# A change to a kernel

A Trainium2 kernel in raw Bass. Each change is traced through the code before it is run; then its result is given, and at the end why.

## The inputs

From the reference program:

~~~python
kernel_name = 'mk_decoder_postln_d2_seqx_r4_3f0a8c'
~~~

The reference program's inputs, by name, type and shape:

~~~text
x: float32 [8, 256, 512]
ctx_1024: float32 [8, 256, 256]
fside_BxSx2_0: float32 [8, 256, 2]
mask_BxS2_bf1: bool [8, 256]
L0_attn_Wq: float32 [2048, 512]
L0_attn_Wkv: float32 [256, 512]
L0_attn_Wkvh: float32 [32, 512]
L0_attn_Wg: float32 [32, 512]
L0_attn_Wout: float32 [512, 2048]
L0_xattn_Wq: float32 [512, 512]
L0_xattn_Wkv: float32 [256, 1024]
L0_xattn_Wout: float32 [512, 512]
L0_xattn_bout: float32 [512]
L0_ffn_gate_w: float32 [8, 512]
L0_ffn_w_up: float32 [1408, 512]
L0_ffn_w_gate: float32 [1408, 512]
L0_ffn_w_down: float32 [512, 1408]
L0_ffn_up_A: float32 [8, 16, 512]
L0_ffn_up_B: float32 [8, 1408, 16]
L0_ffn_gate_A: float32 [8, 16, 512]
L0_ffn_gate_B: float32 [8, 1408, 16]
L0_ffn_down_A: float32 [8, 16, 1408]
L0_ffn_down_B: float32 [8, 512, 16]
L1_attn_Wq: float32 [512, 512]
L1_attn_Wk: float32 [512, 128]
L1_attn_Wv: float32 [512, 128]
L1_attn_Wo: float32 [512, 512]
L1_attn_bo: float32 [512]
L1_xattn_Wq: float32 [512, 2048]
L1_xattn_Wk: float32 [256, 1024]
L1_xattn_Wv: float32 [256, 1024]
L1_xattn_Wo: float32 [2048, 512]
L1_ffn_w1: float32 [2048, 512]
L1_ffn_g1: float32 [512]
L1_ffn_w2: float32 [2048, 512]
L1_ffn_g2: float32 [512]
L1_ffn_w3: float32 [512, 2048]
L1_ffn_g3: float32 [2048]
~~~

## The kernel

This version passes the check below. Parts that the changes do not touch are left out, as marked.

~~~python
from contextlib import ExitStack
import numpy as np
import concourse.bass as bass
from concourse import mybir
F32 = mybir.dt.float32
F16 = mybir.dt.float16
BF16 = mybir.dt.bfloat16
U8 = mybir.dt.uint8
U32 = mybir.dt.uint32
ALU = mybir.AluOpType
ACT = mybir.ActivationFunctionType
X_AXIS = mybir.AxisListType.X
P = 128
B = 8
# ... lines 15 to 27 left out
        self.handle = handle
# ... lines 29 to 32 left out
    handle, value = counter.count(b, n)
# ... lines 34 to 39 left out
        ins.then_inc(self.counter.handle, 1)
        self.n += 1
        after(self.eng, self.counter, self.b, self.n)
    def check(self):
        assert self.n == self.counter.per_seq, (self.n, self.counter.per_seq)
SIZE = {F32: 4, F16: 2, BF16: 2, U8: 1, U32: 4}
TOP = 229344
def place(nc, name, shape, dt, at):
    return nc.alloc_sbuf_tensor_at(name, shape, dt, offset=at)
# ... lines 49 to 54 stand in the diff
        return self
# ... lines 56 to 68 stand in the diff
        return place(self.nc, f"{self.tag}_{name}", shape, dt, here)
    def counter(self, name, per_seq):
        return Counter(self.sem(name), per_seq)
    def sem(self, name):
        self.sems.append(self.stack.enter_context(self.nc.semaphore(f"{self.tag}_{name}")))
        return self.sems[-1]
def three(pe, out, a_hi, a_lo, b_hi, b_lo, first, last):
    pe.matmul(out, a_hi, b_hi, start=first, stop=False, skip_group_check=True)
    pe.matmul(out, a_hi, b_lo, start=False, stop=False, skip_group_check=True)
    return pe.matmul(out, a_lo, b_hi, start=False, stop=last, skip_group_check=True)
def load_and_split(nc, sc, G, pieces):
    flat = []
    for src, hi, lo in pieces:
# ... lines 82 to 85 left out
        for k0 in range(0, k, step):
            for c0 in range(0, n, width):
                at = (slice(None), slice(k0, min(k, k0 + step)), slice(c0, c0 + width))
                flat.append((src[at], hi[at], lo[at], p, at[1].stop - k0, width))
# ... lines 90 to 93 left out
    with nc.Block() as block:
        def staged(i, p, k, n):
            return stage[0:p, i % NSTAGE, 0:k * n].rearrange("p (k n) -> p k n", k=k)
        @block.sync
        def _(sp):
            for i, (src, hi, lo, p, k, n) in enumerate(flat):
                if i >= NSTAGE:
                    sp.wait_ge(lo_done, i - NSTAGE + 1)
                sp.dma_start(staged(i, p, k, n), src).then_inc(landed[i % NSTAGE], 16)
        @block.scalar
        def _(act):
            for i, (src, hi, lo, p, k, n) in enumerate(flat):
                act.wait_ge(landed[i % NSTAGE], 16 * (i // NSTAGE + 1))
                act.copy(hi, staged(i, p, k, n)).then_inc(hi_done, 1)
        @block.vector
        def _(dve):
            for i, (src, hi, lo, p, k, n) in enumerate(flat):
                dve.wait_ge(hi_done, i + 1)
                dve.tensor_tensor(lo, staged(i, p, k, n), hi, ALU.subtract).then_inc(lo_done, 1)
class Lasting:
    def __init__(self, nc, stack):
        self.nc, self.stack = nc, stack
    def sem(self, name):
        return self.stack.enter_context(self.nc.semaphore(name))
class Feed:
    def __init__(self, sc, name, stage, items, thr=None, mask=None, first=None):
        self.stage, self.items, self.ring, self.thr, self.mask = stage, items, stage.shape[1], thr, mask
        self.first, self.alone = first, first.shape[1] if first is not None else 0
        self.landed = [sc.sem(f"{name}_landed{i}") for i in range(self.alone + self.ring)]
        self.high_done, self.done = sc.sem(f"{name}_high"), sc.sem(f"{name}_done")
        self.masked = sc.sem(f"{name}_masked") if mask is not None else None
        self.signed = sc.sem(f"{name}_signed") if mask is not None else None
# ... lines 126 to 159 left out
    def low(self, dve, n):
        for i in range(self.low_at, self.low_at + n):
            kind, src, hi, lo = self.items[i]
            raw = self.staged(i)
            if kind == "sum":
                self.has_landed(dve, i)
                last = dve.tensor_reduce(lo, raw.rearrange("p k (a n) -> p (k a) n", n=256), X_AXIS, ALU.add,
                                         apply_absolute_value=True)
            elif kind == "split":
                dve.wait_ge(self.high_done, self.highs[i])
                last = dve.tensor_tensor(lo, raw, hi, ALU.subtract)
            elif kind == "sign":
                dve.wait_ge(self.high_done, self.highs[i])
                last = dve.scalar_tensor_tensor(hi, raw, self.thr[:, lo:lo + 1], hi, ALU.is_gt, ALU.mult)
            else:
                self.has_landed(dve, i)
                m = self.mask[:, self.masks % 2, :].rearrange("p (k n) -> p k n", k=raw.shape[1])
                dve.tensor_scalar(m, raw, self.thr[:, 3 + lo:4 + lo], None, ALU.is_lt).then_inc(self.masked, 1)
                self.masks += 1
                dve.wait_ge(self.masked, self.masks)
                last = dve.scalar_tensor_tensor(hi, raw, self.thr[:, lo:lo + 1], m, ALU.is_gt, ALU.subtract)
            last.then_inc(self.done, 1)
        self.low_at += n
def split_pieces(src, hi, lo, k, n):
    K, M = src.shape[1], src.shape[2]
    out = []
    for c in range(0, M, n):
        for k0 in range(0, K, k):
            at = (slice(None), slice(k0, k0 + k), slice(c, c + n))
            out.append(("split", src[at], hi[at], lo[at]))
# ... lines 190 to 206 left out
        at = slice(n * P, (n + 1) * P)
# ... lines 208 to 216 left out
def add_and_measure(dve, s, b, n, y, y_ready, G, steps, scale=None):
# ... lines 218 to 220 left out
    if scale is None:
# ... lines 222 to 242 left out
def attn0(nc, G, W):
    H, D = 16, 128
# ... lines 245 to 250 left out
    SPLIT_Q, TURN_P, PV, WO, NORM = 1, 2, 3, 5, 21
    FIRST, LAST = AT_X[0], (B - 1) * H + NORM + 3
    with Scope(nc, "a0", G.low) as sc:
# ... lines 254 to 309 left out
        def due(t, places, shift=0):
            out = []
            for i, at in enumerate(places):
                b, rest = divmod(t - shift - at, H)
                if rest == 0 and 0 <= b < B:
                    out.append((b, i))
            return out
        def head(t, lag):
            return t - lag if 0 <= t - lag < B * H else None
        def turns(t):
            out = [("k", b, i) for b, i in due(t, AT_K)]
            if head(t, TURN_P) is not None:
                out.append(("p", *divmod(head(t, TURN_P), H)))
            return out
        def uses(t):
            first = [] if head(t, 0) is None else [("s", *divmod(head(t, 0), H))]
# ... lines 326 to 344 left out
        with nc.Block() as block:
            @block.sync
            def _(sp):
                def fetch_x(b):
                    sp.dma_start(G.x[:, b * NT:(b + 1) * NT, :], W["x"][b].rearrange("(n p) e -> p n e", p=P))\
                        .then_inc(x_in[b], 16)
                fetch_x(0)
                own.fetch(sp, 1)
                sp.dma_start(rope_k[:, :, :, :], W["rope_k"].rearrange("a (n p) d -> p a n d", p=P)).then_inc(consts, 16)
                own.fetch(sp, 3)
                sp.dma_start(rope_q[:, :, :], W["rope_q"].rearrange("a d n -> d a n")).then_inc(consts, 16)
                tables.fetch(sp)
                own.fetch(sp, NWQ - 4)
                fetch_x(1)
                own.fetch(sp, len(own.items) - NWQ)
                for b in range(2, B):
                    fetch_x(b)
                sp.wait_ge(own.done, len(own.items))
                G.c0.feed.fetch(sp, G.c0.feed.ring)
                for b in range(B):
                    sp.wait_ge(x_in[b], 16)
                sp.wait_ge(consts, 32)
            @block.gpsimd
            def _(pool):
# ... lines 369 to 400 left out
                        .then_inc(s.rstd_ready, 1)
                for t in range(FIRST, LAST):
                    for b, j in due(t, AT_K, -1):
                        head_keys(b, j)
                    if head(t, 1) is not None:
                        weigh(head(t, 1))
                    for b, j in due(t, AT_Q, SPLIT_Q):
                        low_q(b, j)
                    for b, j in due(t, AT_Q):
# ... lines 410 to 415 stand in the diff
                    no = turn_no[key]
                    if no >= 2:
                        pe.wait_ge(s.t_lo, no - 1)
                    for out, src in blocks:
                        last = pe.transpose(out, src, G.ident[:, :])
                    last.then_inc(s.t_ready, 1)
                def turn_k(b, j):
                    no = 8 * b + j
                    pe.wait_ge(s.kh_ready, no + 1)
# ... lines 425 to 525 left out
                for t in range(FIRST, LAST):
                    if head(t, 0) is not None:
                        scores(head(t, 0))
                    for b, j in due(t, AT_K):
                        turn_k(b, j)
                    for lag in (WO + 1, WO):
                        if t % 2 == 0 and head(t, lag) is not None:
                            project(head(t, lag))
                    if head(t, TURN_P) is not None:
                        turn_p(head(t, TURN_P))
# ... lines 536 to 545 left out
                    if head(t, PV) is not None:
                        pv(head(t, PV))
            @block.scalar
            def _(act):
# ... lines 550 to 571 left out
                def hi_o(a):
                    act.wait_ge(s.o_ready, a + 1)
                    act.copy(oT[0][:, a % H, :], O[:, 0:N]).then_inc(s.o_hi, 1)
# ... lines 575 to 577 left out
                for t in range(FIRST, LAST):
# ... lines 579 to 581 left out
                    if head(t, 0) is not None:
                        expo(head(t, 0))
# ... lines 584 to 586 left out
                    if head(t, TURN_P) is not None:
                        hi_p(head(t, TURN_P))
                    for b, j in due(t, AT_Q, SPLIT_Q):
                        no = 8 * b + j
                        act.wait_ge(s.q_ready, no + 1)
                        act.copy(qT[0][:, 2 * j:2 * j + 2, :], heads2(q_rot[:, no % 2, :])).then_inc(s.q_hi, 1)
                    for b, n in due(t, AT_X):
                        ps = made(("x", b, n))
                        act.copy(xT[0][:, b % 2, :, n * P:(n + 1) * P], ps[:, :].rearrange("p (k t) -> p k t", k=KE))\
                            .then_inc(s.x_hi, 1)
# ... lines 597 to 602 stand in the diff
                            act.wait_ge(s.g_sum, b)
                        act.activation(g_abs[:, :], ps[0:2 * H, N:2 * N], ACT.Abs).then_inc(s.g_act, 1)
                        act.wait_ge(s.g_act, 3 * b + 1)
# ... lines 606 to 613 stand in the diff
                        tables.sines(act)
            @block.vector
            def _(dve):
                dve.memset(g_cum[:, 0:1], 0.0)
                chained = [0]
                def step(ins):
                    chained[0] += 1
                    ins.then_inc(s.chain, 1)
                    dve.wait_ge(s.chain, chained[0])
                def low(key, out_lo, out_hi):
                    dve.wait_ge(s.t_hi, turn_no[key] + 1)
                    dve.tensor_tensor(out_lo, turn_bank(key)[:, :].rearrange("p (k t) -> p k t", k=HC), out_hi,
                                      ALU.subtract).then_inc(s.t_lo, 1)
# ... lines 627 to 692 left out
                for t in range(FIRST, LAST):
                    if head(t, 0) is not None:
                        rowmax(head(t, 0))
                    for b, j in due(t, AT_K):
                        c, n = divmod(j, NT)
                        at = (slice(None), slice(c * HC, (c + 1) * HC), slice(n * P, (n + 1) * P))
                        low(("k", b, j), kT[1][at], kT[0][at])
                    if head(t, 1) is not None:
                        invert(head(t, 1))
# ... lines 702 to 713 left out
                    if head(t, TURN_P) is not None:
                        lo_p(head(t, TURN_P))
# ... lines 716 to 735 left out
                    if head(t, PV) is not None:
                        lo_o(head(t, PV))
                    if t in OWN:
                        own.low(dve, OWN[t])
# ... lines 740 to 793 left out
def small_attention(nc, G, W, tag, H, D, KVH, causal, from_ctx, bias_dram, at, w, low, fed=None):
    GD = 4 * D
    HB = P // GD
    QB, KB = H // HB, KVH // HB
# ... lines 798 to 801 left out
    GB = GH // HB
# ... lines 803 to 809 left out
    KH = H if HB > 1 else KVH
    by_row = not causal
    NQS = 1 if by_row else 2
    with Scope(nc, tag, low) as sc:
        wq, wkv, wo = w.wq, w.wkv, w.wo
        cT, rope, own = (w.cT, w.rope, w.feed) if from_ctx else (None, None, None)
# ... lines 816 to 819 left out
        kS = sc.sb("kS", [P, 2, KH, N], F16)
# ... lines 821 to 832 left out
        feed = Feed(sc, "feed", sc.sb("feed", [P, 4, 1024], F32), fed) if fed else None
# ... lines 834 to 845 left out
        s.zeroed, s.landed = sc.sem("zeroed"), sc.sem("bias_landed")
# ... lines 847 to 852 left out
        def pieces_at(t):
            i, slot = divmod(t, H)
            out = []
            for kind, n in (("x", 0), ("x", 1), *kv_kinds, ("q", 0), ("q", 1)):
                b, rest = divmod(t - at[f"{kind}{n}"], H)
                if rest == 0 and 0 <= b + 1 < B:
                    out.append((kind, b + 1, n))
            for j, place in enumerate(at["sk"]):
                b, rest = divmod(t - place, H)
                if rest == 0 and 0 <= b + 1 < B:
                    out.append(("sk", b + 1, j))
            for g in range(NG):
                b, rest = divmod(t - at["peak"] - g * GH, H)
                if rest == 0 and 0 <= b + 1 < B:
                    out.append(("peak", b + 1, g))
            for kind in ("o", "y"):
                for n in range(NT):
                    if at[f"{kind}{n}"] == slot and 0 <= i - 1 < B:
                        out.append((kind, i - 1, n))
            return out
        def feeds(t):
            return feed is not None and t >= 0 and t % 6 == 3 and t // 6 < len(feed.items)
        def own_pieces(t):
            return (3, 1, 1, 1, 1, 1, 1, 1)[t - FIRST] if own is not None and t - FIRST < 8 else 0
        def needs_weights(pe, kind, b):
            if own is None:
# ... lines 879 to 889 left out
        for t in range(FIRST, LAST):
            for kind, b, n in pieces_at(t):
# ... lines 892 to 894 left out
                freed.append((s.bank_act if who == "act" else s.bank_dve, freed_by[who]))
# ... lines 896 to 904 left out
        def pv_head(t):
            b, h = divmod(t - at["PV"], H)
# ... lines 907 to 918 left out
        with nc.Block() as block:
            @block.sync
            def _(sp):
                sp.dma_start(bias[:, :], bias_dram.rearrange("(a n) -> a n", a=1).broadcast_to([P, E]))\
                    .then_inc(s.landed, 16)
                if own:
                    own.fetch(sp, len(own.items) - own.fetched)
                if feed:
                    feed.fetch(sp, len(feed.items))
                def rows_to_slots(b, g):
                    j = NG * b + g
                    if j:
                        sp.wait_ge(s.row_landed, 32 * j)
                    sp.wait_ge(*is_free("peak", b, g))
                    for e in range(HB):
                        row = e * GD + 3 * D
                        sp.dma_start(qS[row:row + 1, b % 2, GB * g:GB * (g + 1), :],
                                     peak_rows[e * GB:(e + 1) * GB, j % 2, :]).then_inc(s.row_landed, 16)
                if by_row:
                    for b in range(B):
                        for g in range(NG):
                            rows_to_slots(b, g)
                if from_ctx:
                    last_read = max(use[kind, B - 1, n] for kind in ("k", "v", "q") for n in range(NT))
                    sp.wait_ge(s.bank_ready, last_read + 1)
                    G.f0.feed.fetch(sp, G.f0.feed.alone)
                sp.wait_ge(s.landed, 16)
            @block.gpsimd
            def _(pool):
                pool.memset(q_stack[:, :, :, :, 3, :], 0.0).then_inc(s.zeroed, 1)
                if by_row:
                    pool.memset(peak[:, :, :, :], 0.0).then_inc(s.zeroed, 1)
                else:
                    pool.memset(shift[:, :], -1.0 / SHIFT).then_inc(s.zeroed, 1)
                pool.memset(k_stack[:, :, :, 3, 1:D], 0.0).then_inc(s.zeroed, 1)
# ... lines 954 to 959 stand in the diff
                    c, sn = part[:, u % 2, 0, :], part[:, u % 2, 1, :]
                    pool.tensor_tensor(c, c, sn, ALU.add).then_inc(s.rot_ready, 1)
                def stack_lo(b, kind, n):
                    u = unit(b, kind, n)
                    pool.wait_ge(s.rot_hi, u + 1)
                    out, hi = (q_stack[:, b % NQS, n, :, 1, :], q_stack[:, b % NQS, n, :, 0, :]) if kind == "q" else \
                        (k_stack[:, n, :, 2, :], k_stack[:, n, :, 0, :])
                    pool.tensor_tensor(out, part[:, u % 2, 0, :].rearrange("p (h d) -> p h d", d=D), hi, ALU.subtract)\
# ... lines 968 to 973 left out
                for t in range(FIRST, LAST):
# ... lines 975 to 983 left out
                    for kind, b, n in pieces_at(t - 1):
                        if kind == "o":
                            if b:
                                pool.wait_ge(s.x_done, NT * (b - 1) + n + 1)
                            pool.tensor_tensor(G.r[:, n, :], G.x[:, b * NT + n, :], bias[:, :], ALU.add)\
                                .then_inc(s.r_biased, 1)
                    for kind, b, n in pieces_at(t - 3):
                        if kind == "y":
# ... lines 992 to 997 stand in the diff
                    K = KE if kind == "q" or not from_ctx else KSRC
                    w = wq if kind == "q" else wkv
                    cols = {"q": slice(0, E), "k": slice(0, KW), "v": slice(KW, 2 * KW), "kv": slice(0, 2 * KW)}[kind]
                    if kind in ("q", "kv"):
                        pe.wait_ge(*is_free("x", b, n))
                        a, rows = xT, slice(n * P, (n + 1) * P)
                    else:
                        a, rows = cT, slice(b * N + n * P, b * N + (n + 1) * P)
# ... lines 1006 to 1056 left out
                def k_of(h):
                    return h if HB > 1 else h * KVH // H
                def scores(b, h):
# ... lines 1060 to 1066 left out
                    for n in range(NT):
                        w = (n + 1) * P if causal else N
                        last = pe.matmul(S[:, first:first + w], qS[:, b % 2, h // HB, n * P:(n + 1) * P],
                                         kS[:, b % 2, k_of(h), 0:w], start=True, stop=not causal,
# ... lines 1071 to 1076 left out
                def scores_turned(b, h):
# ... lines 1078 to 1085 left out
                    for m in range(NT):
                        q0 = m * P if causal else 0
                        out = S[:, m * N:m * N + N - q0]
                        last = pe.matmul(out, kS[:, b % 2, k_of(h), m * P:(m + 1) * P], qS[:, b % 2, h // HB, q0:N],
# ... lines 1090 to 1112 left out
                for t in range(FIRST, LAST):
                    if (found := peak_head(t)) is not None:
# ... lines 1115 to 1117 left out
                    if (found := pv_head(t)) is not None:
                        pv(*found)
                    for kind, b, n in pieces_at(t):
# ... lines 1121 to 1123 left out
                        if kind == "sk" and b == 0 and n == 0:
                            pe.wait_ge(s.zeroed, 8 if HB > 1 else 6)
# ... lines 1126 to 1137 left out
            def move_stack(copy, b, j):
# ... lines 1139 to 1143 left out
                if HB == 1:
                    return copy(kS[:, b % 2, b0:b0 + nb, rows], src)
                out = kS[:, b % 2, HB * b0:HB * (b0 + nb), rows].rearrange("p (j e) n -> p j e n", e=HB)
                copy(out[0:GD, :, 0, :], src[0:GD])
                return copy(out[GD:P, :, 1, :], src[GD:P])
            @block.scalar
            def _(act):
# ... lines 1151 to 1172 left out
                for t in range(FIRST, LAST):
# ... lines 1174 to 1214 left out
                    if feeds(t):
                        feed.high(act, 1)
# ... lines 1217 to 1221 left out
            @block.vector
            def _(dve):
# ... lines 1224 to 1274 left out
                def low(b, kind, n):
                    bank = bank_of(kind, b, n)
                    dve.wait_ge(s.hi_done, hi_at[kind, b, n])
                    rows = slice(n * P, (n + 1) * P)
                    if kind in ("x", "o"):
                        hi, lo = xT if kind == "x" else oT
                        ins = dve.tensor_tensor(lo[:, :, rows], bank[:, :].rearrange("p (k t) -> p k t", k=KE),
                                                hi[:, :, rows], ALU.subtract)
                    elif kind == "q":
                        st = q_stack[:, b % NQS, n, :, :, :]
                        dve.memset(st[:, :, 3, 0:1], 0.0)
                        ins = dve.scalar_tensor_tensor(st[:, :, 1, :], bank[:, :].rearrange("p (h d) -> p h d", d=D),
                                                       SCALE, st[:, :, 0, :], ALU.mult, ALU.subtract)
                    elif kind == "v":
                        ins = low_value(b, n, bank[:, 0:KW])
                    else:
                        dve.wait_ge(s.v_done, NT * b + n + 1)
                        low_value(b, n, bank[:, KW:2 * KW])
                        ins = dve.tensor_tensor(k_stack[:, n, :, 2, :], bank[:, 0:KW].rearrange("p (h d) -> p h d", d=D),
                                                k_stack[:, n, :, 0, :], ALU.subtract)
                    ins.then_inc(s.bank_dve, 1)
# ... lines 1296 to 1310 left out
                    dve.wait_ge(s.r_biased, NT * b + n + 1)
                    dve.tensor_tensor(G.r[:, n, :], bank_of("y", b, n)[:, :], G.r[:, n, :], ALU.add)\
                        .then_inc(s.bank_dve, 1)
                    dve.wait_ge(*is_free("y", b, n))
                    step(dve.bn_stats(G.stats[:, n, :], G.r[:, n, :]))
                    dve.memset(G.junk[:, :], 0.0)
                    step(dve.bn_aggr(G.mv[:, n, :], G.stats[:, n, :]))
                    dve.tensor_scalar(G.ve[:, n:n + 1], G.mv[:, n, 1:2], EPS, None, ALU.add).then_inc(s.var_ready, 1)
                def normalize(b, n):
# ... lines 1320 to 1329 stand in the diff
                    if own_pieces(t):
                        own.low(dve, own_pieces(t))
                    for kind, b, n in pieces_at(t - 1):
                        if kind in ("x", "o", "v", "kv") or (kind == "q" and not from_ctx):
                            low(b, kind, n)
                        elif kind in ("q", "k"):
                            rotate_parts(b, kind, n)
                        elif kind == "sk" and frees_bank(kind, n) == "dve":
                            if from_ctx and b == 0 and n == 0:
                                dve.wait_ge(s.zeroed, 8 if HB > 1 else 6)
# ... lines 1340 to 1347 left out
                    if (found := peak_head(t)) is not None:
# ... lines 1349 to 1352 left out
                    if (found := pv_head(t - 1)) is not None and found[1] % GH == GH - 1:
# ... lines 1354 to 1357 left out
                    if feeds(t):
                        feed.low(dve, 1)
def xattn0(nc, G, W):
    small_attention(nc, G, W, "c0", 32, 16, 32, False, True, W["L0_xattn_bout"],
                    {"k0": -11, "x0": -10, "x1": -9, "k1": -8, "q0": -5, "q1": -2, "o0": 10, "o1": 12, "v0": 14,
                     "v1": 17, "y0": 16, "y1": 19, "sk": [1, 3, 5, 7, 9, 11, 13, 15], "S": 17,
                     "peak": 26, "PV": 7}, G.c0, G.c0.end)
def attn1(nc, G, W):
# ... lines 1366 to 1369 left out
    small_attention(nc, G, W, "a1", 16, 32, 4, True, False, W["L1_attn_bo"],
                    {"x0": 0, "x1": 0, "kv0": 2, "kv1": 5, "q0": 4, "q1": 8, "o0": 9, "o1": 11, "y0": 13,
                     "y1": 15, "sk": [5, 6, 7, 9, 9, 9], "S": 10, "peak": 14, "PV": 7}, G.a1, G.low, fed)
def ffn0(nc, G, W):
# ... lines 1374 to 1378 left out
    with Scope(nc, "f0", G.f0.end) as sc:
# ... lines 1380 to 1382 left out
        zm, own, known = G.f0.zm, G.f0.feed, G.f0.known
# ... lines 1384 to 1408 left out
        feed = Feed(sc, "feed", G.f0.later,
# ... lines 1410 to 1449 left out
        with nc.Block() as block:
            @block.sync
            def _(sp):
                sp.dma_start(expert_of[:, :], W["expert_of"]).then_inc(consts, 16)
                sp.dma_start(row_pick[:, :, :], W["row_pick"]).then_inc(consts, 16)
                own.fetch(sp, len(own.items) - own.fetched)
                sp.wait_ge(own.done, own.alone)
                feed.fetch(sp, len(feed.items))
                sp.wait_ge(consts, 32)
            @block.gpsimd
            def _(pool):
                for b in range(B):
                    steps = Steps(pool, s.pool_chain, b)
                    after(pool, s.act_a_ready, b, 1)
                    after(pool, s.mask_ready, b, 1)
                    m = mask[:, 0:1, :].broadcast_to([P, 2, N])
                    pool.tensor_tensor(am[:, 0, :, :], act_a[:, :, :], m, ALU.mult)
                    steps.done(pool.tensor_tensor(a_part[0][:, 0, :, :], act_a[:, :, :], m, ALU.mult))
                    pool.tensor_tensor(a_part[1][:, 0, :, :], am[:, 0, :, :], a_part[0][:, 0, :, :], ALU.subtract)\
                        .then_inc(s.a_split0.handle, 1)
                    after(pool, s.c_ready, b, 1)
                    for t in range(TH_):
                        r = t % 2
                        after(pool, s.ch_lo, b, t - 1)
                        after(pool, s.h0, b, t + 1)
                        pool.tensor_tensor(ch[:, r, 0, :], h[:, 0, r, :], c[:, 0, :], ALU.mult)
                        after(pool, s.h1, b, t + 1)
                        steps.done(pool.tensor_tensor(ch[:, r, 1, :], h[:, 1, r, :], c[:, 1, :], ALU.mult))
                        pool.tensor_tensor(ch[:, r, 2, :], ch[:, r, 0, :], ch[:, r, 1, :], ALU.add)\
                            .then_inc(s.ch_ready.handle, 1)
                        if t == 0 and b:
                            for n in range(NT):
                                rstd_on_pool(pool, s, b - 1, n, G)
# ... lines 1483 to 1488 stand in the diff
                    if b == 0 and key in known:
                        pe.wait_ge(own.done, known[key])
                def low_rank_down(b):
                    after(pe, s.z_parts, b, 1)
                    has_weights(b, "dB")
                    for n in range(NT):
                        at = slice(n * P, (n + 1) * P)
                        three(pe, Y[n][:, :], zs[0][:, at], zs[1][:, at], dB[0][:, 0, :], dB[1][:, 0, :], False, True)\
# ... lines 1497 to 1593 left out
            @block.scalar
            def _(act):
                own.high(act, 2)
                x_high(act, 0, s, xT, G.psS)
                own.high(act, 6)
                for b in range(B):
                    after(act, s.a_ready, b, 1)
                    act.copy(act_a[:, :, :], G.psP[1][:, :].rearrange("p (u n) -> p u n", u=2))\
                        .then_inc(s.act_a_ready.handle, 1)
                    after(act, s.wneg_ready, b, 1)
                    act.activation(wexp[:, :], G.psO[0][0:2, 0:N], ACT.Exp, bias=wneg[:, :], accum_out=wsum[:, :])\
                        .then_inc(s.wexp_ready.handle, 1)
                    if b == 0:
                        own.high(act, 5)
                    for i in range(TH_ + 2):
                        if i < TH_:
                            after(act, s.base_ready, b, i + 1)
                            after(act, s.h0, b, i - 1)
                            act.activation(sil[:, 0, i % 2, :], U[i % NU][:, 0:N], ACT.Silu)\
                                .then_inc(s.sil0.handle, 1)
                        if 1 <= i <= TH_:
                            t = i - 1
                            after(act, s.delta_ready, b, t + 1)
                            after(act, s.h1, b, t - 1)
                            act.activation(sil[:, 1, t % 2, :], U[t % NU][:, 0:N], ACT.Silu)\
                                .then_inc(s.sil1.handle, 1)
                        if i == 1:
                            after(act, s.c_wide, b, 1)
                            act.copy(c[:, :, :], G.psO[1][:, :].rearrange("p (j n) -> p j n", j=2))\
                                .then_inc(s.c_ready.handle, 1)
                        if i >= 2:
                            t = i - 2
                            after(act, s.ch_ready, b, t + 1)
                            after(act, s.down_done, b, t - 1)
                            act.copy(chs[0][:, t % 2, :, :], ch[:, t % 2, :, :]).then_inc(s.ch_hi.handle, 1)
                        if b == 0:
                            own.high(act, OWN[i])
                    if 1 <= b <= len(feed.items):
                        feed.high(act, 1)
                    x_high(act, b + 1, s, xT, G.psS)
            @block.vector
            def _(dve):
# ... lines 1636 to 1649 left out
                own.low(dve, 2)
                x_low(dve, 0, s, xT, G.psS)
                own.low(dve, 2)
                for b in range(B):
# ... lines 1654 to 1667 left out
                    if b == 0:
                        own.low(dve, 2)
# ... lines 1670 to 1675 left out
                    if b == 0:
                        own.low(dve, 2)
# ... lines 1678 to 1691 left out
                    if b == 0:
                        own.low(dve, 5)
                    for i in range(TH_ + 2):
# ... lines 1695 to 1709 left out
                        if b == 0:
                            own.low(dve, OWN[i])
# ... lines 1712 to 1716 left out
                    if 1 <= b <= len(feed.items):
                        feed.low(dve, 1)
# ... lines 1719 to 1730 left out
def xattn1(nc, G, W):
    H, KVH, D = 16, 8, 128
    NS, NPB = 2, 3
    SCALE = float(1.0 / np.sqrt(np.float32(D)))
    with Scope(nc, "c1", G.low, G.c1_at) as sc:
# ... lines 1736 to 1757 left out
        up = Scope(nc, "c1", G.a1_at)
# ... lines 1759 to 1762 left out
        for i, d in enumerate(drams):
            for j in range(8):
                k, c = divmod(j, 2) if i < 2 else (j, 0)
                src = d[:, k:k + 1, c * 1024:(c + 1) * 1024] if i < 2 else d[:, 2 * j:2 * j + 2, :]
                fed.append(("sum", src, None, part[:, i, 4 * j:4 * j + 4]))
        for c in range(4):
            for i in range(2):
                for k in (0, 2):
                    at = (slice(None), slice(k, k + 2), slice(c * E, (c + 1) * E))
                    fed.append((("sign", "signs")[len(fed) % 2], drams[i][at], G.w12[i][at], i))
        feed = Feed(sc, "feed", up.sb("feed", [P, 3, 1024], F32), fed, G.thr, larger)
        NSUM = 24
        SIGNS = [0] * 2 + [1] * H + [0]
# ... lines 1776 to 1803 left out
        with nc.Block() as block:
            @block.sync
            def _(sp):
                sp.dma_start(seen_rows8[:, :], W["seen"].rearrange("(a b) n -> a (b n)", a=1).broadcast_to([P, B * N]))\
                    .then_inc(landed, 16)
                sp.dma_start(seen_col8[:, :], W["seen_cols"]).then_inc(landed, 16)
                feed.fetch(sp, len(feed.items))
                after(sp, s.pr_ready, B - 1, NPR)
                for i in range(2):
                    sp.dma_start(G.g12[:, i, :], W[f"L1_ffn_g{i + 1}"].rearrange("(a n) -> a n", a=1).broadcast_to([P, E]))\
                        .then_inc(gain_landed, 16)
                sp.dma_start(G.g3[:, :], W["L1_ffn_g3"].rearrange("(a n) -> a n", a=1).broadcast_to([P, 4 * E]))\
                    .then_inc(gain_landed, 16)
                sp.wait_ge(landed, 32)
                sp.wait_ge(gain_landed, 48)
            @block.gpsimd
            def _(pool):
                pool.wait_ge(masks_ready, 1)
                def see(b):
                    after(pool, s.pr_lo, b, 0)
# ... lines 1824 to 1832 stand in the diff
                            inv[:, h % NPB, :].rearrange("p (n a) -> p n a", a=1).broadcast_to([P, NT, N]),
# ... lines 1834 to 1839 stand in the diff
                    after(pe, s.t_lo, b, g - 1)
                    for out, src in blocks:
                        last = pe.transpose(out, src, G.ident[:, :])
                    last.then_inc(s.t_ready.handle, 1)
                def scores(b, h):
                    after(pe, s.pr_lo, b, Q0 + h // 2 + 1)
                    if h >= NS:
                        after(pe, s.m_ready, b, h - NS + 1)
                    S, hk = SB[h % NS], h // 2
# ... lines 1849 to 1854 left out
                for b in range(B):
# ... lines 1856 to 1905 left out
                    def project(h):
                        after(pe, s.o_lo, b, h + 1)
                        if b == 0 and h % 2 == 0:
                            pe.wait_ge(feed.done, h // 2 + 1)
# ... lines 1910 to 1927 left out
            @block.scalar
            def _(act):
# ... lines 1930 to 1937 left out
                for b in range(B):
                    after(act, s.seen_ready, b, 1)
                    for i in range(NPR):
# ... lines 1941 to 1952 left out
                        if b == 0 and i % 2:
                            feed.high(act, 1)
                        if i == Q0 + 4 or i == Q0 + 6:
                            expo(b, (i - Q0 - 4) // 2)
                    if b == 1:
                        feed.high(act, NSUM)
# ... lines 1959 to 1964 left out
                    def hi_o(h):
                        after(act, s.o_ready, b, h + 1)
                        act.copy(oT[0][:, h, :], G.psO[h % 2][:, 0:N]).then_inc(s.o_hi.handle, 1)
                    for i in range(2, H + 3):
# ... lines 1969 to 1972 left out
                        if i >= 3:
                            hi_o(i - 3)
                        if b == B - 1:
                            feed.high(act, SIGNS[i])
# ... lines 1977 to 1980 left out
            @block.vector
            def _(dve):
# ... lines 1983 to 2024 left out
                for b in range(B):
                    after(dve, s.seen_ready, b, 1)
                    for i in range(NPR):
# ... lines 2028 to 2051 left out
                        if b == 0 and i % 2:
                            feed.low(dve, 1)
# ... lines 2054 to 2060 left out
                        after(dve, s.t_hi, b, h + 1)
                        dve.tensor_tensor(pT[1][:, h % 2, :, :], G.psT[h % 2][:, :].rearrange("p (m n) -> p m n", m=NT),
                                          pT[0][:, h % 2, :, :], ALU.subtract).then_inc(s.t_lo.handle, 1)
                    def lo_o(h):
                        after(dve, s.o_hi, b, h + 1)
                        dve.tensor_tensor(oT[1][:, h, :], G.psO[h % 2][:, 0:N], oT[0][:, h, :], ALU.subtract)\
                            .then_inc(s.o_lo.handle, 1)
                    for i in range(2, H + 3):
                        if i < H:
# ... lines 2070 to 2083 stand in the diff
                            last = dve.tensor_reduce(total[:, i:i + 1], part[:, i, :], X_AXIS, ALU.add)
                        last.then_inc(w_step, 3)
                        made[0] += 3
                    x_low(dve, b + 1, s, xT, G.psS)
                    add_x(b)
                for n in range(NT):
                    measure(B - 1, n)
                dve.wait_ge(logs_done, 1)
# ... lines 2092 to 2095 left out
def ffn1(nc, G, W):
    HID = 2048
    NCH = HID // E
    KH = HID // P
    T = B * NT
    ROUND = float(1.5 * 2 ** 23)
    with Scope(nc, "f1", G.low, G.c1_at) as sc:
        w12, w3, g12, g3, c127 = G.w12, G.w3, G.g12, G.g3, G.c127
        up = Scope(nc, "f1", G.a1_at)
        w3_dram = kt_view(W["L1_ffn_w3T"])
        fed = [(("sign", "signs")[j % 2], w3_dram[:, 2 * j:2 * j + 2, :], w3[:, 2 * j:2 * j + 2, :], 2) for j in range(8)]
        feed = Feed(sc, "feed", up.sb("feed", [P, 4, 1024], F32), fed, G.thr, up.sb("larger", [P, 2, 1024], F16))
# ... lines 2108 to 2142 left out
        with nc.Block() as block:
            @block.sync
            def _(sp):
                feed.fetch(sp, len(fed))
                for b in range(B):
                    sp.wait_ge(s.x_done, NT * (b + 1))
                    sp.dma_start(G.out[:, b * NT:(b + 1) * NT, :], G.x[:, b * NT:(b + 1) * NT, :]).then_inc(out_done, 16)
                sp.wait_ge(out_done, 16 * B)
            @block.gpsimd
            def _(pool):
# ... lines 2153 to 2186 left out
                        pool.tensor_scalar(G.x[:, t, :], G.r[:, n, :], G.mv[:, n, 0:1], G.rstd[:, n:n + 1],
                                           ALU.subtract, ALU.mult).then_inc(s.x_done, 1)
                weigh_x(0)
                for t in range(T + 4):
                    weigh_h(t - 1, 0)
                    rms_x(t)
                    rms_h(t - 2)
                    weigh_h(t - 1, 1)
                    weigh_x(t + 1)
# ... lines 2196 to 2201 stand in the diff
                    if 0 <= t < T:
                        pe.wait_ge(s.xr_ready, t + 1)
                        if t:
                            pe.wait_ge(s.xq_ready, t)
                        bank = XT[:, :].bitcast(F16)
                        for k in range(2 * KE):
                            last = pe.transpose(bank[:, k * P:(k + 1) * P],
                                                xr[:, t % 2, k // KE, (k % KE) * P:(k % KE + 1) * P], G.ident_h[:, :])
                        last.then_inc(s.xt_ready, 1)
# ... lines 2211 to 2233 left out
                def down(t):
                    if 0 <= t < T:
                        if t:
                            pe.wait_ge(s.y_read, t)
                        else:
                            pe.wait_ge(feed.done, len(fed))
# ... lines 2240 to 2253 left out
            @block.scalar
            def _(act):
# ... lines 2256 to 2309 left out
                for t in range(T + 4):
# ... lines 2311 to 2319 left out
                    if 1 <= t <= 3:
                        feed.high(act, (0, 3, 3, 2)[t])
            @block.vector
            def _(dve):
# ... lines 2324 to 2410 left out
                for t in range(T + 4):
# ... lines 2412 to 2425 left out
                    if 1 <= t <= 3:
                        feed.low(dve, (0, 3, 3, 2)[t])
# ... lines 2428 to 2430 left out
    seen = a["mask_BxS2_bf1"].view(np.uint8)
# ... lines 2432 to 2450 left out
def plan_c0(nc, G, W, lasting):
    c0 = G.c0 = Names()
    sc = Scope(nc, "c0", G.low)
# ... lines 2454 to 2459 left out
    at = TOP - 4096
# ... lines 2461 to 2466 left out
    c0.feed = Feed(lasting, "c0_own", ring, wkv[:1] + cT[:1] + wq + wkv[1:] + cT[1:] + wo)
def plan_f0(nc, G, W, lasting, first_at, first):
    HID, TH_ = 1408, 11
    f0 = G.f0 = Names()
    sc = Scope(nc, "f0", G.low, G.a1_at)
# ... lines 2472 to 2476 left out
    f0.later = sc.sb("feed", [P, 3, 1024], F32)
# ... lines 2478 to 2485 left out
    def bring(key, dram, pair, rows, cols):
        at = (slice(None), rows, cols)
        items.append(("split", kt_view(W[dram])[at], pair[0][at], pair[1][at]))
# ... lines 2489 to 2516 left out
    f0.feed = Feed(lasting, "f0_own", place(nc, "f0_ring", [P, 5, 1024], F32, G.a1_at), items,
                   first=place(nc, "f0_first", [P, first, 1024], F32, first_at))
def plan(nc, G):
    G.low = -(-nc.sbuf_base // 32) * 32
    sizes = (("wq", [P, KE, E]), ("wkv", [P, KE, 2 * P]), ("wo", [P, KE, E]))
    G.a1_at = TOP - sum(2 * span(shape, F16) for _, shape in sizes)
    a1 = Scope(nc, "a1", G.a1_at)
# ... lines 2524 to 2527 left out
    c1 = Scope(nc, "c1", G.c1_at, G.a1_at)
    G.c1 = Names()
    G.c1.wq, G.c1.wk, G.c1.wv, G.c1.cT = ([c1.sb(f"{name}{i}", shape, F16) for i in range(2)] for name, shape in sizes)
    f1 = Scope(nc, "f1", G.c1_at, G.a1_at)
# ... lines 2532 to 2535 left out
def build(nc, W, out, layers=6):
    with ExitStack() as stack:
        G = Names()
        G.STAGE, G.NSTAGE = 1024, 14
        def sb(name, shape, dt):
            return stack.enter_context(nc.sbuf_tensor(name, shape, dt))
# ... lines 2542 to 2559 left out
        lasting = Lasting(nc, stack)
        plan_c0(nc, G, W, lasting)
        plan_f0(nc, G, W, lasting, G.c0.wq_at, 8)
        bank = lambda name: stack.enter_context(nc.psum_tensor(name, [P, 512], F32))
# ... lines 2564 to 2567 left out
        const_step = stack.enter_context(nc.semaphore("const_step"))
        with nc.Block() as block:
            @block.gpsimd
            def _(pool):
                pool.memset(G.ident[:, :], 0.0).then_inc(const_step, 1)
                pool.memset(G.causal[:, :], 0.0).then_inc(const_step, 1)
                pool.memset(G.ones[:, :], 1.0)
                pool.memset(G.ones_h[:, :], 1.0)
                pool.memset(G.minus_half[:, :], -0.5)
                pool.wait_ge(const_step, 2)
                pool.affine_select(out=G.ident[:, :], in_=G.ident[:, :], compare_op=ALU.not_equal, fill=1.0,
                                   base=0, pattern=[[-1, P]], channel_multiplier=1).then_inc(const_step, 1)
                pool.affine_select(out=G.causal[:, :], in_=G.causal[:, :], compare_op=ALU.is_ge, fill=MASKED,
                                   base=0, pattern=[[-1, P]], channel_multiplier=1)
                pool.wait_ge(const_step, 3)
                pool.tensor_copy(G.ident_b[:, :], G.ident[:, :])
# ... lines 2584 to 2589 stand in the diff
    from concourse.bass_utils import run_bass_kernel_spmd as run
    def rope_tables(scale):
        half = 64
        inv = 10000.0 ** (-np.arange(0, 2 * half, 2, dtype=np.float32) / np.float32(2 * half))
        ang = np.arange(N, dtype=np.float32)[:, None] * inv.astype(np.float32)[None, :]
        cos, sin = np.cos(ang), np.sin(ang)
        return (np.stack([np.concatenate([cos, cos], 1), np.concatenate([-sin, sin], 1)]) * scale).astype(np.float32)
    def by_dimension(tables):
        return np.stack([tables[0], np.roll(tables[1], 64, axis=1)]).transpose(0, 2, 1)
# ... lines 2599 to 2618 left out
~~~

## The check

Each version is built for the chip and then run in the instruction-level simulator with its race detector on. The run must end, and the outputs must be finite and agree with the reference within bounds. A version can fail by a data race, a semaphore race, a deadlock, NaN or inf, wrong values, a read of memory that it has not written, or a refusal by the build. The simulator fills memory that was never written with NaN and refuses most reads of bytes that still belong to an earlier tile.

## Change 1, to the kernel above

~~~diff
--- before.py
+++ after.py
@@ -49,6 +49,7 @@
 def span(shape, dt):
     return -(-int(np.prod(shape[1:])) * SIZE[dt] // 32) * 32
 class Scope:
+    stale = []
     def __init__(self, nc, tag, at, end=TOP):
         self.nc, self.tag, self.at, self.end, self.stack, self.sems = nc, tag, at, end, ExitStack(), []
     def __enter__(self):
@@ -56,13 +57,16 @@
     def __exit__(self, *a):
         if a[0]:
             return False
-        print("SEMS", self.tag, len(self.sems), [h.num if hasattr(h,"num") else h for h in self.sems][:3])
-        with self.nc.Block() as block:
-            @block.gpsimd
-            def _(pool):
-                for handle in self.sems:
-                    pool.sem_clear(handle)
-        self.stack.close()
+        Scope.free_stale()
+        Scope.stale.append(self)
+    def clear_stale(pool):
+        for scope in Scope.stale:
+            for handle in scope.sems:
+                pool.sem_clear(handle)
+    def free_stale():
+        for scope in Scope.stale:
+            scope.stack.close()
+        Scope.stale.clear()
     def sb(self, name, shape, dt):
         here, self.at = self.at, self.at + span(shape, dt)
         assert self.at <= self.end, (self.tag, name, self.at)
@@ -410,6 +414,7 @@
                         add_q(b, j)
                     for b, n in due(t, (NORM, NORM)):
                         rstd(b, n)
+                Scope.clear_stale(pool)
             @block.tensor
             def _(pe):
                 def turn(key, blocks):
@@ -597,6 +602,8 @@
                     for b, _ in due(t, (AT_KV,)):
                         ps = made(("kv", b, 0))[:, :].rearrange("p (n d) -> p n d", n=NT)
                         act.copy(v[0][:, b % 2, :, :], ps[:, :, D:2 * D]).then_inc(s.v_hi, 1)
+                    if head(t, PV) is not None:
+                        hi_o(head(t, PV))
                     for b, _ in due(t, (AT_GATES,)):
                         ps = made(("gates", b, 0))
                         if b:
@@ -606,8 +613,6 @@
                         act.activation(g_abs[:, :], g_abs[:, :], ACT.Exp, scale=-1.0).then_inc(s.g_act, 1)
                         act.wait_ge(s.g_act, 3 * b + 2)
                         act.activation(g_log[:, :], g_abs[:, :], ACT.Ln, bias=1.0).then_inc(s.g_act, 1)
-                    if head(t, PV) is not None:
-                        hi_o(head(t, PV))
                     if t in OWN:
                         own.high(act, OWN[t])
                     if t == AT_Q[0] + 3:
@@ -954,6 +959,10 @@
                 pool.memset(k_stack[:, :, :, 3, 0:1], SHIFT).then_inc(s.zeroed, 1)
                 pool.memset(v_ones[0][:, :, :, :, D:VW], 1.0).then_inc(s.zeroed, 1)
                 pool.memset(v_ones[1][:, :, :, :, D:VW], 0.0).then_inc(s.zeroed, 1)
+                if HB > 1:
+                    halves = kS[:, :, :, :].rearrange("p c (j e) n -> p c j e n", e=HB)
+                    pool.memset(halves[GD:P, :, :, 0, :], 0.0).then_inc(s.zeroed, 1)
+                    pool.memset(halves[0:GD, :, :, 1, :], 0.0).then_inc(s.zeroed, 1)
                 def add_parts(b, kind, n):
                     u = unit(b, kind, n)
                     pool.wait_ge(s.rot_parts, u + 1)
@@ -992,6 +1001,7 @@
                             pool.wait_ge(s.var_ready, NT * b + n + 1)
                             pool.tensor_tensor(G.rstd[:, n:n + 1], G.ve[:, n:n + 1], G.minus_half[:, 0:1], ALU.pow)\
                                 .then_inc(s.rstd_ready, 1)
+                Scope.clear_stale(pool)
             @block.tensor
             def _(pe):
                 def project(b, kind, n):
@@ -1320,10 +1330,6 @@
                     dve.wait_ge(s.rstd_ready, NT * b + n + 1)
                     dve.tensor_scalar(G.x[:, b * NT + n, :], G.r[:, n, :], G.mv[:, n, 0:1], G.rstd[:, n:n + 1],
                                       ALU.subtract, ALU.mult).then_inc(s.x_done, 1)
-                if HB > 1:
-                    halves = kS[:, :, :, :].rearrange("p c (j e) n -> p c j e n", e=HB)
-                    dve.memset(halves[GD:P, :, :, 0, :], 0.0).then_inc(s.zeroed, 1)
-                    dve.memset(halves[0:GD, :, :, 1, :], 0.0).then_inc(s.zeroed, 1)
                 if not from_ctx:
                     dve.wait_ge(s.zeroed, 8 if HB > 1 else 6)
                 for t in range(FIRST, LAST):
@@ -1483,6 +1489,7 @@
                     steps.check()
                 for n in range(NT):
                     rstd_on_pool(pool, s, B - 1, n, G)
+                Scope.clear_stale(pool)
             @block.tensor
             def _(pe):
                 def has_weights(b, *key):
@@ -1824,9 +1831,9 @@
                     pool.tensor_copy(seen_now[:, :], seen_col[:, bass.ds(b * NT, NT)]).then_inc(s.seen_ready.handle, 1)
                 see(0)
                 for b in range(B):
-                    if b + 1 < B:
-                        see(b + 1)
                     for h in range(H):
+                        if h == 4 and b + 1 < B:
+                            see(b + 1)
                         after(pool, s.i_ready, b, h + 1)
                         pool.tensor_tensor(
                             prob[:, h % NPB, :, :], prob[:, h % NPB, :, :],
@@ -1834,6 +1841,7 @@
                             ALU.mult).then_inc(s.p_ready.handle, 1)
                     for n in range(NT):
                         rstd_on_pool(pool, s, b, n, G)
+                Scope.clear_stale(pool)
             @block.tensor
             def _(pe):
                 def turn(b, g, blocks):
@@ -2070,14 +2078,14 @@
                             rowmax(b, i)
                         if i < H + 2:
                             lo_p(i - 2)
+                        if 1 <= b <= 4 and 4 <= i < 16 and i % 2:
+                            feed.low(dve, 1)
+                        if b == B - 1:
+                            feed.low(dve, SIGNS[i - 1])
                         if i >= 3:
                             lo_o(i - 3)
                         if i < H:
                             invert(b, i)
-                        if 1 <= b <= 4 and 4 <= i < 16 and i % 2:
-                            feed.low(dve, 1)
-                        if b == B - 1:
-                            feed.low(dve, SIGNS[i])
                     if b == 5:
                         then(dve.memset(total[:, :], 0.0))
                         for i in range(3):
@@ -2196,6 +2204,7 @@
                     weigh_h(t - 1, 2)
                     weigh_h(t - 1, 3)
                     normal(t - 4)
+                Scope.clear_stale(pool)
             @block.tensor
             def _(pe):
                 def turn_x(t):
@@ -2584,6 +2593,11 @@
                 pool.tensor_copy(G.ident_h[:, :], G.ident[:, :])
         for layer in LAYERS[:layers]:
             layer(nc, G, W)
+        with nc.Block() as block:
+            @block.gpsimd
+            def _(pool):
+                Scope.clear_stale(pool)
+        Scope.free_stale()
 LAYERS = [attn0, xattn0, ffn0, attn1, xattn1, ffn1]
 def kernel(**inputs):
     import concourse.bacc as bacc
~~~

### Trace

1. Hunks in order.
- a. `Scope`: adds the class list `stale`. `__exit__` no longer clears semaphores in a block of its own; it calls `free_stale()` and then appends itself. `clear_stale(pool)` clears the semaphores of listed scopes.
- b. `attn0`, `small_attention`, `ffn0`, `xattn1`, `ffn1`: `Scope.clear_stale(pool)` ends each Pool program.
- c. `attn0` ScalarE: `hi_o` moves ahead of the gates block (`s.o_ready`, `s.o_hi`, `s.g_act`, `s.g_sum`, `O`, `oT[0]`).
- d. `small_attention`: the two `kS` half memsets move from VectorE to Pool (`s.zeroed`).
- e. `xattn1` Pool: `see(b + 1)` moves to `h == 4` (`seen_now`, `s.seen_ready`, `s.pr_lo`).
- f. `xattn1` VectorE: the `feed.low` calls move ahead of `lo_o` and `invert`, and `SIGNS[i]` becomes `SIGNS[i - 1]`.
- g. `build`: a last Pool block clears, then `free_stale()`.

2. Hunks a, b, g, life of a scope. `attn0`: `stale` is empty, nothing is cleared, and exit lists a0. `xattn0`: c0 allocates while a0's handles are still open, so the numbers differ. Its Pool clears a0's handles. Exit closes a0 and lists c0. `ffn0` can take a0's numbers, which are zero by then. Finally `ffn1` clears c1's handles, and the last block clears f1's. Every scope is cleared once before its numbers are released. `__exit__` now returns None, which suppresses nothing.

3. Is a clear ordered against the waits on those semaphores? The waits on scope k's handles all lie in layer k's `nc.Block()`, and the clear is in the next block. The old clear also stood in the block after, with no wait of its own, so both depend on the block end. The next user is layer k+2 at the earliest, one more block end later. Are late increments possible? `attn0`'s SP waits `x_in[b]` to 16 and `consts` to 32. The feeds that cross layers use `Lasting` semaphores (`Feed(lasting, "c0_own", ...)`, `Feed(lasting, "f0_own", ...)`), which are never in `scope.sems`. The scopes `up`, `plan_c0` and `plan_f0` are not entered with `with`, so they never reach `stale`. This closes.

4. Semaphore count. Two adjacent scopes are now live together. The Trainium skill, "Trainium Kernel Development and Optimization", gives 256 semaphores per core. The allocation lines are mostly left out, so the total cannot be formed. A refusal is possible but is not shown by the printed lines.

5. Hunk c. `hi_o` waits `s.o_ready >= a + 1`, from `pv`, the last PE item of tick t. Could `pv` need the gates activations of the same tick? `made(("gates", b, 0))` comes from PE earlier in that tick or before it. On VectorE, the part at lines 716 to 735 precedes `lo_o` and may wait on `s.g_act`. That part now waits on `pv(t)` through ScalarE. `pv` needs `lo_p` of the head turned at t - 1, and a free `O` from `lo_o(t - 1)`. Both come before that VectorE part, so no cycle shows. The bodies of `pv` and of the PE gates step are left out. `hi_o` keeps its own wait, and the `g_abs` chain keeps all of its waits.

6. Hunk d. With `GD = 4 * D`, `xattn0` has D = 16, GD = 64, HB = 2, and `attn1` has D = 32, GD = 128, HB = 1, so only `xattn0` runs the memsets. Pool now increments `s.zeroed` 6 + 2 = 8 times, which matches `8 if HB > 1 else 6`. PE waits 8 before the first `sk`. The F16 memsets cover SBUF partitions 64 to 127 and 0 to 63, which is legal for GpSimd. `move_stack` writes `out[0:GD, :, 0, :]` and `out[GD:P, :, 1, :]`, the halves the memsets leave alone. The removed VectorE lines held no wait. The two other waits shown are both for the full count, so no partial value becomes ambiguous.

7. Hunk e. `see(b + 1)` waits `after(pool, s.pr_lo, b + 1, 0)`, all of batch b's projections, and then overwrites `seen_now`. That wait stays inside `see`. At b = 0 Pool runs h = 0 to 3, then `see(1)`. Does completion of `pr_lo` for batch 0 need Pool past h = 3? Of the head work, the projection loop holds only that of heads 0 and 1 (`rowmax`, `expo`, `invert`), which Pool serves without blocking. ScalarE and VectorE wait `seen_ready` for b + 1 only at the top of batch b + 1. At b = 7 the guard `b + 1 < B` skips it, so the count is still 8. The write only moves later.

8. Hunk f, counts. `SIGNS = [0] * 2 + [1] * H + [0]` has 19 entries, with ones at 2 to 17. With `i` from 2 to 18, `SIGNS[i - 1]` reads indices 1 to 17: 0 at i = 2, then 1 at i = 3 to 18. The total is 16, which equals the 4 × 2 × 2 sign pieces. For b = 1 to 4, i = 5, 7, ..., 15 gives 6 × 4 = 24 = `NSUM`, unchanged.

9. Hunk f, order. ScalarE keeps `SIGNS[i]`, so sign piece j has its high at the end of ScalarE trip j + 2. Its low is now in VectorE trip j + 3, before `lo_o(j)`. `lo_o(j)` waits on `hi_o(j)` in ScalarE trip j + 3, which follows that high in program order. So the new wait asks for less than the next line asks. With a ring of 3, piece j + 3 is fetched after low j (trip j + 3) and its high runs in ScalarE trip j + 5. Does VectorE up to the low of trip j + 3 need ScalarE past trip j + 4? `rowmax(b, i)` and `lo_p(i - 2)` also preceded the low before the change. `lo_p(j + 1)` needs ScalarE about trip j + 3, so one trip of slack remains. First piece: high at i = 2, low at i = 3. Last piece j = 15: its `feed.high` call at i = 17, low at i = 18.

10. Hunk f, data. Does the "sum" kind block? It waits only on `has_landed`, and SP fetches on `done`, so it cannot close a cycle. The final low now runs at i = 18. `G.thr` is read later than before, and its writer precedes it. The `mask` double buffer alternates as before, with `dve.wait_ge(self.masked, self.masks)`. `lo_p` now directly precedes `low`, and they touch different buffers (`pT`, `part`, `G.w12`). SP reaches `after(sp, s.pr_ready, B - 1, NPR)` slightly later, then loads `G.g12` and `G.g3`. Those loads were already concurrent with the tail of the lows. The last low reads only the stage and writes `G.w12`, which `ffn1` reads after the block end.

11. Weighing. No printed line produces a certain fault. The riskiest new act is the deferred `sem_clear`. It is closed by `Scope.free_stale()` running only after the block that clears, at the next scope's exit or at the end of `build`. The remaining risks are the semaphore total with two scopes live (a refusal, step 4), and a cycle hidden in the left-out lines of `attn0` or `xattn1`. The forecast is a pass.

Verdict before the run: it passes the check (chance of passing: 69 in 100).

### Result

The version failed with a data race.

~~~text
RaceCondition: Serialization hazard (Pool instruction with Q7 core 4 writing SBUF partitions 64-79 then Pool instruction with Q7 core 0 writing SBUF partitions 64-79): the earlier instruction is Pool instruction #485 and engine Pool is only synchronized with Pool instructions through #479 when the current instruction issues; two Q7 cores both reading, or both writing, the same 16 SBUF partitions at the same time can corrupt data and hang the Pool engine (seen on trn2 hardware). Make the Pool engine wait for the earlier instruction's completion before it issues the current one.
Earlier instruction:
I-11706 :  PL Memset out=[dt.float16@c0_v_ones1_11537_set+16:[[2176, 128], [17, 128]]] mode=Const constant=0  update:S[c0_zeroed]++1
Current instruction:
I-11707 :  PL Memset out=[dt.float16@c0_kS_11533_set+1048576:[[16384, 64], [512, 32], [1, 256]]] mode=Const constant=0  update:S[c0_zeroed]++1
~~~

## Trying a fix

The earlier instruction, #485, is the `v_ones[1]` memset on 128 partitions, where core 4 writes 64-79. The current one, on `kS`, covers 64 partitions from 64 (`halves[GD:P]`, GD = 64). Cores count from the operand's start, so core 0 also writes 64-79. Pool is synchronized through #479 only, six memsets short. Hunk d set this off by moving the half memsets from VectorE to Pool; step 6 checked only counts and legality. Pool must wait for `s.zeroed` to reach 6. The same slip follows: later 128-partition Pool work, such as `add_parts`, may overlap the upper-half memset, and no printed wait before it covers that memset. A wait for 8 after the pair covers this. Both waits keep the memsets on Pool. Between the halves none is needed: their partitions differ.

~~~diff
--- before.py
+++ after.py
@@ -961,7 +961,9 @@
                 pool.memset(v_ones[1][:, :, :, :, D:VW], 0.0).then_inc(s.zeroed, 1)
                 if HB > 1:
+                    pool.wait_ge(s.zeroed, 6)
                     halves = kS[:, :, :, :].rearrange("p c (j e) n -> p c j e n", e=HB)
                     pool.memset(halves[GD:P, :, :, 0, :], 0.0).then_inc(s.zeroed, 1)
                     pool.memset(halves[0:GD, :, :, 1, :], 0.0).then_inc(s.zeroed, 1)
+                    pool.wait_ge(s.zeroed, 8)
                 def add_parts(b, kind, n):
                     u = unit(b, kind, n)
~~~

In `xattn0` exactly six memsets increment `s.zeroed` before the halves, so 6 means all have completed; the two later increments are ordered after that wait. The wait for 8 guards the following Pool work. Both counts come from Pool's own earlier instructions, so neither wait can close a cycle. No semaphore or memory is added. A second fault in `xattn1` or the deferred clears could still show, but the printed lines suggest none. Chance of passing: 85 in 100.

The patched version passed the check.

The pass confirms that the two waits cure the reported overlap in the simulator; the patched version was not run on a chip. They give up overlap between the `kS` memsets and neighbouring Pool work. No run tested the wait for 8 alone, so its need is not proven. The shape of `part` and the calls of `add_parts` are left out, so the overlap after the pair is inferred. The cause's "step 6 checked only counts and legality" is false: step 6 also compared the halves that `move_stack` writes.

## Why change 1 failed

The rule that decides the case comes from the message: two Q7 cores must not both read, or both write, the same 16 SBUF partitions at the same time. It fired here across two different tensors. The Trainium skill, "GPSIMD Engine Reference", agrees that consecutive Pool instructions are no barrier between cores.

In the passing kernel these two memsets ran on VectorE, so no Q7 core ran them. The message says that such an overlap can corrupt data and hang the Pool engine, as seen on trn2 hardware.

The trace in hindsight. Step 6 stopped at a sentence that is true of each memset alone: "The F16 memsets cover SBUF partitions 64 to 127 and 0 to 63, which is legal for GpSimd." It checked legality, the count of 8 and the bytes that `move_stack` writes, but not the Pool neighbours. The printed code showed a memset that starts at partition GD right after memsets over `[:, ...]`, with no `pool.wait_ge` between. That called for asking which core serves which partitions in each.

Step 11 therefore ranked the deferred `sem_clear` as the riskiest act and omitted these memsets. Its "No printed line produces a certain fault" is false: the diff prints the `v_ones[1]` memset and the `kS` memsets with no wait between them. Step 10's "its writer precedes it" rests on lines that are left out. Step 10 was also wrong in "The last low reads only the stage": the printed `low` for the sign pieces also reads `self.thr` and, by kind, `hi` or the mask. SP's loads into `G.g12` and `G.g3` name none of these, and the order also stands in the patched version, which passed. Step 9's "So the new wait asks for less than the next line asks" fits only the pieces of kind "sign": for kind "signs" the printed `low` calls `has_landed` and does not wait on `high_done`.

The counts of steps 6 and 8 (8, 16, 24) hold. The refusal that step 4 left open did not come. The trace named no second fault, and the code behind its remaining risks also stands in the patched version.

To carry over. When a compute instruction moves onto GpSimd, compare its operands' start partitions with those of the Pool instructions before and after it. Where the starts differ and both instructions read, or both write, the same partitions, look for a wait between the two that covers the earlier one's completion, even if the tensors differ.
